# A change to a kernel

A Trainium2 kernel in Tile. Each change is traced through the code before it is run; then its result is given, and at the end why.

## The inputs

The reference program's inputs, by name, type and shape:

~~~text
x: float32 [1, 4096, 512]
ctx_1024: float32 [1, 3202, 512]
itok_BxS2_4_31999: int32 [1, 3202]
ctxb_2048x64: float32 [1, 3202, 64]
L0_xattn_A: float32 [64, 64]
L0_xattn_Bmat: float32 [512, 64]
L0_xattn_Cmat: float32 [64, 512]
L0_xattn_W_in: float32 [512, 512]
L0_xattn_b_in: float32 [512]
L0_xattn_W_qkv: float32 [1536, 512]
L0_xattn_b_qkv: float32 [1536]
L0_xattn_W_o: float32 [512, 512]
L0_xattn_b_o: float32 [512]
L0_xattn_W_prog: float32 [512, 64]
L0_xattn_b_prog: float32 [512]
L0_xattn_g1: float32 [512]
L0_xattn_beta1: float32 [512]
L0_xattn_g2: float32 [512]
L0_xattn_beta2: float32 [512]
~~~

## The kernel

This version passes the check below. Parts that the changes do not touch are left out, as marked.

~~~python
from contextlib import ExitStack
import concourse.bass as bass
import concourse.tile as tile
from concourse import mybir
from concourse.masks import make_identity
from concourse._compat import with_exitstack
F32 = mybir.dt.float32
BF16 = mybir.dt.bfloat16
I32 = mybir.dt.int32
AF = mybir.ActivationFunctionType
ALU = mybir.AluOpType
AX = mybir.AxisListType
PSUM = bass.MemoryType.PSUM
DRAM = bass.MemoryType.DRAM
T, S2, H, NH, HD, NS = 4096, 3202, 512, 8, 64, 64
P = 128
NC = H // P
NCH = 26
CK = 124
NDC = NCH // 2
GC = 4
QB = 512
# ... lines 23 to 29 stand in the diff
NCK = T // L // 2
TOL = 2.0**-21
def keys(c):
    return CK if c < GC else CK - 1
def key0(c):
    return c * (CK - 1) + min(c, GC)
@with_exitstack
def xattn_ssm_kernel(
    ctx: ExitStack,
    tc: tile.TileContext,
    x: bass.AP,
    ctx_in: bass.AP,
    ctxb: bass.AP,
    at: bass.AP,
    bmat: bass.AP,
    cmat: bass.AP,
    w_in: bass.AP,
    b_in: bass.AP,
    wqkv_t: bass.AP,
    b_qkv: bass.AP,
    wo_t: bass.AP,
    b_o: bass.AP,
    wprog_t: bass.AP,
    b_prog: bass.AP,
    g1: bass.AP,
    beta1: bass.AP,
    g2: bass.AP,
    beta2: bass.AP,
    out: bass.AP,
):
# ... lines 60 to 67 stand in the diff
    make_identity(nc, ident)
    ones = const.tile([P, HD], F32, name="ones")
    nc.vector.memset(ones, 1.0)
    neg_half = const.tile([P, 1], F32, name="neg_half")
    nc.gpsimd.memset(neg_half, -0.5)
    g1s = const.tile([P, NC], F32, name="g1s")
    be1s = const.tile([P, NC], F32, name="be1s")
    g2s = const.tile([P, NC], F32, name="g2s")
    be2s = const.tile([P, NC], F32, name="be2s")
    bqkv = const.tile([P, 3 * NC], F32, name="bqkv")
    for t, src in ((g1s, g1), (be1s, beta1), (g2s, g2), (be2s, beta2), (bqkv, b_qkv)):
        nc.sync.dma_start(t, src)
    wc = const.tile([P, NC, NS], F32, name="wc")
    bu = const.tile([P, 1], F32, name="bu")
    rowb = const.tile([P, H], F32, name="rowb")
    modb = const.tile([P, H], F32, name="modb")
    a_t = const.tile([P, P], F32, name="a_t")
    nc.vector.memset(a_t, 0.0)
    actx = ctx.enter_context(ExitStack())
    kv = actx.enter_context(tc.tile_pool(name="kv", bufs=1))
    wq = kv.tile([P, NC, H], F32, name="wq")
    wo = kv.tile([P, NC, H], F32, name="wo")
    ln = actx.enter_context(tc.tile_pool(name="ln", bufs=2))
    def normalize(xt, n, name, later=False):
        st = ln.tile([P, nc.vector.BN_STATS_DIM], F32, tag="st", name=f"st_{name}")
        nc.vector.bn_stats(st[:n], xt[:n])
        mv = ln.tile([P, nc.vector.BN_AGGR_DIM], F32, tag="mv", name=f"mv_{name}")
        nc.vector.bn_aggr(mv[:n], st[:n])
        ve = ln.tile([P, 1], F32, tag="ve", name=f"ve_{name}")
        nc.gpsimd.tensor_scalar(ve[:n], mv[:n, 1:2], EPS, None, ALU.add)
        rstd = ln.tile([P, 1], F32, tag="rstd", name=f"rstd_{name}")
        nc.gpsimd.tensor_tensor(rstd[:n], ve[:n], neg_half[:n], ALU.pow)
        nmr = ln.tile([P, 1], F32, tag="nmr", name=f"nmr_{name}")
        nc.gpsimd.tensor_scalar(
            nmr[:n], mv[:n, 0:1], rstd[:n], -1.0, ALU.mult, ALU.mult
        )
        def scaled():
            xh = ln.tile([P, H], F32, tag="xh", name=f"xh_{name}")
            nc.scalar.activation(
                xh[:n], xt[:n], AF.Identity, bias=nmr[:n], scale=rstd[:n]
            )
            return xh
        return scaled if later else scaled()
    def transposes(pool, tag, xh, n, name):
        tp = pool.tile([P, NC, P], F32, tag=tag, name=f"tp_{name}")
        for c in range(NC):
            nc.tensor.transpose(
                tp[:, c, :n], xh[:n, c * P : (c + 1) * P], ident[:n, :n]
            )
        return tp[:, :, :n]
    prep = ExitStack()
    kps = prep.enter_context(tc.tile_pool(name="kps", bufs=2, space=PSUM))
    wp = prep.enter_context(tc.tile_pool(name="wkv", bufs=1))
    cin = prep.enter_context(tc.tile_pool(name="cin", bufs=3))
    ctp = prep.enter_context(tc.tile_pool(name="cT", bufs=2))
    wk = wp.tile([P, NC, H], F32, name="wk")
    wv = wp.tile([P, NC, H], F32, name="wv")
    wsrc = wqkv_t.rearrange("(c p) o -> p c o", p=P)
    nc.scalar.dma_start(wk, wsrc[:, :, H : 2 * H])
    nc.scalar.dma_start(wv, wsrc[:, :, 2 * H : 3 * H])
    nc.scalar.dma_start(wq, wsrc[:, :, 0:H])
    nc.scalar.dma_start(wo, wo_t.rearrange("(c p) o -> p c o", p=P))
    bias = const.tile([P, 3 * NC], F32, name="bias")
    for k, w in ((1, wk), (2, wv), (0, wq)):
        pb = kps.tile([P, 512], F32, tag="t", name=f"pb_{k}")
        for o in range(NC):
            for i in range(NC):
                nc.tensor.matmul(
                    pb[:, o : o + 1],
                    w[:, i, o * P : (o + 1) * P],
                    be1s[:, i : i + 1],
                    start=(i == 0),
                    stop=(i == NC - 1),
                )
        nc.vector.tensor_tensor(
            bias[:, k * NC : (k + 1) * NC],
            pb[:, :NC],
            bqkv[:, k * NC : (k + 1) * NC],
            ALU.add,
        )
        for i in range(NC):
            nc.vector.tensor_scalar(
                w[:, i, :], w[:, i, :], g1s[:, i : i + 1], None, ALU.mult
            )
    nc.vector.tensor_scalar(bias[:, :NC], bias[:, :NC], HD**-0.5, None, ALU.mult)
    for g in range(0, NCH, GC):
        chunks = range(g, min(g + GC, NCH))
        k0 = key0(g)
        n_g = sum(keys(c) for c in chunks)
        ct = ctp.tile([P, NC, GC * CK], F32, tag="ct", name=f"ct_{g}")
        for c in chunks:
            n, o = keys(c), key0(c) - k0
            xt = cin.tile([CK, H], F32, tag="cx", name=f"cx_{c}")
            nc.sync.dma_start(xt[:n], ctx_in[key0(c) : key0(c) + n, :])
            xh = normalize(xt, n, f"c{c}")
            copy = nc.vector.tensor_copy if c % 2 else nc.scalar.copy
            copy(ct[:, :, o : o + n], transposes(kps, "t", xh, n, f"c{c}"))
            pv = kps.tile([P, 512], F32, tag="v", name=f"pv_{c}")
            for i in range(NC):
                nc.tensor.matmul(
                    pv[:n, :H],
                    ct[:, i, o : o + n],
                    wv[:, i, :],
                    start=(i == 0),
                    stop=(i == NC - 1),
                )
# ... lines 174 to 180 stand in the diff
            for i in range(NC):
                nc.tensor.matmul(
                    pk[:, :n_g],
                    wk[:, i, hp * P : (hp + 1) * P],
                    ct[:, i, :n_g],
                    start=(i == 0),
                    stop=(i == NC - 1),
                )
            ks = cin.tile([P, GC * CK], F32, tag="ks", name=f"ks_{g}_{hp}")
# ... lines 190 to 198 stand in the diff
    ps_s = lctx.enter_context(tc.tile_pool(name="ps_s", bufs=2, space=PSUM))
    ps_b = lctx.enter_context(tc.tile_pool(name="ps_b", bufs=1, space=PSUM))
    ps_o = lctx.enter_context(tc.tile_pool(name="ps_o", bufs=1, space=PSUM))
    with tc.tile_pool(name="prep", bufs=1) as pp:
        for k in (0, NS):
            nc.scalar.dma_start(a_t[k : k + NS, k : k + NS], at)
        win = pp.tile([P, NC, H], F32, name="win")
        nc.scalar.dma_start(win, w_in.rearrange("(c p) i -> p c i", p=P))
        bm = pp.tile([P, NC, NS], F32, name="bm")
        nc.scalar.dma_start(bm, bmat.rearrange("(c p) s -> p c s", p=P))
        bi = pp.tile([P, NC], F32, name="bi")
        nc.scalar.dma_start(bi, b_in)
        pb = ps_o.tile([P, 512], F32, tag="o", name="pb")
        for c in range(NC):
            nc.tensor.matmul(
                pb[:NS, 0:1], bm[:, c, :], bi[:, c : c + 1], start=(c == 0), stop=False
            )
        for i in range(NC):
            pw = ps_m.tile([P, 512], F32, tag="m", name=f"pw_{i}")
            for c in range(NC):
                nc.tensor.matmul(
                    pw[:, :NS],
                    win[:, c, i * P : (i + 1) * P],
                    bm[:, c, :],
                    start=(c == 0),
                    stop=(c == NC - 1),
                )
            nc.vector.tensor_copy(wc[:, i, :], pw[:, :NS])
        for i in range(NC):
            nc.tensor.matmul(
                pb[:NS, 0:1], wc[:, i, :], be2s[:, i : i + 1], start=False, stop=(i == NC - 1)
            )
        for k in (0, NS):
            nc.vector.tensor_copy(bu[k : k + NS], pb[:NS, 0:1])
        for i in range(NC):
            nc.vector.tensor_scalar(
                wc[:, i, :], wc[:, i, :], g2s[:, i : i + 1], None, ALU.mult
            )
        cb = pp.tile([CK, NCH, NS], F32, name="cb")
        a = GC * CK
        nc.scalar.dma_start(
            cb[:, :GC, :], ctxb[:a, :].rearrange("(c p) d -> p c d", p=CK)
        )
        nc.scalar.dma_start(
            cb[: CK - 1, GC:, :], ctxb[a:, :].rearrange("(c p) d -> p c d", p=CK - 1)
        )
        wp_t = pp.tile([NS, H], F32, name="wp_t")
        nc.scalar.dma_start(wp_t, wprog_t)
        bp = pp.tile([1, 2, H], F32, name="bp")
        nc.scalar.dma_start(bp[:, 0, :], b_prog)
        nc.scalar.dma_start(bp[:, 1, :], b_o.rearrange("(a h) -> a h", a=1))
        pm = ps_m.tile([P, 512], F32, tag="m", name="pm")
        for c in range(NCH):
            n = keys(c)
            nc.tensor.matmul(
                pm[:NS, 0:1],
                cb[:n, c, :],
                ones[:n, 0:1],
                start=(c == 0),
                stop=(c == NCH - 1),
            )
        mean = pp.tile([NS, 1], F32, name="mean")
        nc.vector.tensor_scalar(mean, pm[:NS, 0:1], 1.0 / S2, None, ALU.mult)
        ones_row = pp.tile([1, P], F32, name="ones_row")
        nc.vector.memset(ones_row, 1.0)
        def rows(dst, k, name, terms):
            pr = ps_m.tile([P, 512], F32, tag="m", name=f"pr_{name}")
            for i, (left, right) in enumerate(terms):
                nc.tensor.matmul(
                    pr[0:1, :], left, right, start=(i == 0), stop=(i == len(terms) - 1)
                )
            row = pp.tile([1, H], F32, name=f"row_{name}")
            nc.vector.tensor_tensor(row, pr[0:1, :], bp[:, k, :], ALU.add)
            pmod = ps_m.tile([P, 512], F32, tag="m", name=f"pmod_{name}")
            nc.tensor.matmul(pmod, ones_row, row, start=True, stop=True)
            nc.vector.tensor_copy(dst, pmod)
        rows(modb, 0, "mod", [(mean, wp_t)])
        rows(
            rowb,
            1,
            "o",
            [
                (bias[:, 2 * NC + c : 2 * NC + c + 1], wo[:, c, :])
                for c in range(NC)
            ],
        )
    xp_ = actx.enter_context(tc.tile_pool(name="xp", bufs=2))
    xnp = actx.enter_context(tc.tile_pool(name="xnp", bufs=2))
    qp = actx.enter_context(tc.tile_pool(name="qp", bufs=6))
# ... lines 288 to 366 stand in the diff
                        tp[:, a, b, :],
# ... lines 368 to 417 stand in the diff
                )
        if w["last"] and c in PE_SUMS:
            if c == PE_SUMS[0]:
                w["pd"] = ps_m.tile([P, 512], F32, tag="m", name=f"pd_{w['name']}")
            sums(w["pd"], t, n, c == PE_SUMS[0], False)
    def sums(pd, t, n, start, stop):
        for b in range(2):
            for a in range(2):
                nc.tensor.matmul(
                    pd[a * HD : (a + 1) * HD, :QU],
                    ones[:n],
                    t[:n, a, b, :],
# ... lines 430 to 439 stand in the diff
            nc.vector.reciprocal(
                rd[:, t * P : (t + 1) * P], w["pd"][:, t * P : (t + 1) * P]
# ... lines 442 to 472 stand in the diff
                rb[:, t * P : (t + 1) * P],
# ... lines 474 to 519 stand in the diff
            for c in range(NC):
# ... lines 521 to 622 stand in the diff
    outr = out.rearrange("(v c j) o -> v j c o", v=2, j=L)
    done = (NQB - 1) * QB // L - NCK
    rows = {}
    def fetch(v, j, c0, c1, name):
        if (v, j) not in rows or c0 == 0:
            rows[v, j] = tp_.tile([P, H], F32, tag="row", name=f"row_{name}_{v}_{j}", bufs=2 * L)
        t = rows[v, j][c0:c1]
        nc.sync.dma_start(t, x1r[v, j, c0:c1])
        if c0 == 0:
            nc.gpsimd.tensor_tensor(t, t, modb[:c1], ALU.add)
    tails = [project(NQB - 1, (t,), (tp_, NT, NT)) for t in range(NT)]
    for g in tails:
        next(g)
    for j in range(L):
        fetch(0, j, 0, NCK, "c")
        fetch(1, j, 0, done, "c")
    while tails:
        for g in list(tails):
            if next(g, None) is None:
                tails.remove(g)
    for j in range(L):
        fetch(1, j, done, NCK, "c")
    sp = tp_
    c2 = sp.tile([P, H], F32, name="c2")
    for k in (0, NS):
        nc.scalar.dma_start(c2[k : k + NS], cmat)
    a_half = sp.tile([P, P], F32, name="a_half")
    nc.vector.tensor_scalar(a_half, a_t, 0.5, None, ALU.mult)
    thp = ctx.enter_context(tc.tile_pool(name="thp", bufs=2))
    ps_z = ctx.enter_context(tc.tile_pool(name="ps_z", bufs=3, space=PSUM))
    ps_y = ctx.enter_context(tc.tile_pool(name="ps_y", bufs=3, space=PSUM))
    us = sp.tile([P, NCK], F32, name="us")
    nc.vector.memset(us[:, 0:1], 0.0)
    nc.vector.tensor_copy(us[:, 1:], u[:, L - 1, : NCK - 1])
    nc.vector.tensor_copy(us[NS:, 0:1], u[:NS, L - 1, NCK - 1 :])
    he = [sp.tile([P, NCK], F32, name=f"he{i}") for i in range(2)]
    h = sp.tile([P, L, NCK], F32, name="h")
    ok = sp.tile([P, NCK], F32, name="ok")
    def move(dst, t):
        nc.vector.tensor_copy(dst[:, 1:], t[:, : NCK - 1])
        nc.vector.tensor_copy(dst[NS:, 0:1], t[:NS, NCK - 1 :])
    def sweep(first, start, name, each=None):
        banks = {}
        for j in range(first, L):
            q = j // 4
            if q not in banks:
                z = ps_z.tile([P, 4, NCK], F32, tag="z", name=f"z_{name}_{q}")
                if q:
                    nc.tensor.matmul(
                        z, a_t, u[:, 4 * q - 1 : 4 * q + 3, :], start=True, stop=True
                    )
                else:
                    nc.tensor.matmul(z[:, 0, :], a_t, us, start=True, stop=True)
                    nc.tensor.matmul(
                        z[:, 1:, :], a_t, u[:, :3, :], start=False, stop=True,
                        skip_group_check=True,
                    )
                banks[q] = z
            zj = banks[q][:, j % 4, :]
            before = h[:, j - 1, :] if j > first else start
            if before is not None:
                nc.tensor.matmul(
                    zj, a_half, before, start=False, stop=True, skip_group_check=True
                )
            th = thp.tile([P, NCK], F32, tag="th", name=f"th_{name}_{j}")
            nc.scalar.activation(th, zj, AF.Tanh, scale=0.5)
            nc.vector.scalar_tensor_tensor(h[:, j, :], th, 1.0, zj, ALU.add, ALU.mult)
            if each is not None:
                each(j)
    def output(j, name):
        s = thp.tile([P, NCK], F32, tag="st", name=f"st_{name}_{j}")
        nc.vector.scalar_tensor_tensor(s, h[:, j, :], 0.5, u[:, j, :], ALU.mult, ALU.add)
        pys = []
        for v in range(2):
            r = slice(v * NS, (v + 1) * NS)
            py = ps_y.tile([P, H], F32, tag="y", name=f"py_{name}_{j}_{v}")
            pys.append(py)
            nc.tensor.matmul(py, s[r], c2[r], start=True, stop=True)
        for v, py in enumerate(pys):
            y = rows[v, j]
            nc.vector.tensor_tensor(y, py, y, ALU.add)
# ... lines 704 to 711 left out
    top = sp.tile([P, 1], F32, name="top")
    nc.vector.tensor_reduce(
        top, h[:, L - 1, :], AX.X, ALU.max, apply_absolute_value=True
    )
    nc.vector.tensor_scalar(top, top, TOL, None, ALU.mult)
    df = sp.tile([P, NCK], F32, name="df")
    move(he[0], h[:, L - 1, :])
    nc.vector.tensor_tensor(df, he[0], he[1], ALU.subtract)
    nc.vector.tensor_scalar(ok, df, top, None, ALU.is_le)
    nc.vector.tensor_scalar(df, df, -1.0, None, ALU.mult)
    nc.vector.tensor_scalar(df, df, top, None, ALU.is_le)
    nc.vector.tensor_tensor(ok, ok, df, ALU.mult)
    bad = sp.tile([P, 1], F32, name="bad")
    nc.vector.tensor_reduce(bad, ok, AX.X, ALU.add, negate=True)
    nc.vector.tensor_scalar(bad, bad, float(NCK), None, ALU.add)
    pbad = ps_y.tile([P, H], F32, tag="y", name="pbad")
# ... lines 728 to 763 left out
def kernel(**inputs):
# ... lines 765 to 771 left out
    for name, lay in _INS:
# ... lines 773 to 775 left out
        args.append(
            nc.dram_tensor(
                f"in_{name}_dram", a.shape, _mybir.dt.from_np(a.dtype), kind="ExternalInput"
            ).ap()
        )
    args.append(nc.dram_tensor("out_dram", (T, H), F32, kind="ExternalOutput").ap())
# ... lines 782 to 784 left out
    return r.results[0]["out_dram"].reshape(1, T, H)
~~~

## The check

Each version is built for the chip and then run in the instruction-level simulator with its race detector on. The run must end, and the outputs must be finite and agree with the reference within bounds. A version can fail by a data race, a semaphore race, a deadlock, NaN or inf, wrong values, a read of memory that it has not written, or a refusal by the build. The simulator fills memory that was never written with NaN and refuses most reads of bytes that still belong to an earlier tile. Tile gives a tile its slot at its first write; tiles of one tag take their slots in the order in which the code first writes them, while other ready work may be reordered; a deadlock over slots is found when the kernel is built.

## Change 1, to the kernel above

~~~diff
--- before.py
+++ after.py
@@ -23,7 +23,8 @@
 NQB = T // QB
 NT = QB // P
 QU = QB // 2
-LAG = 3
+NSL = -(-NDC // 2)
+LAG = 1
 EPS = 1e-5
 L = 16
 WARM = 8
@@ -60,8 +61,8 @@
     nc = tc.nc
     dram = ctx.enter_context(tc.tile_pool(name="dram", bufs=1, space=DRAM))
     x1d = dram.tile([T, H], F32, name="x1d")
-    kd = dram.tile([NC, NDC, P, 2 * CK], F32, name="kd")
-    vd = dram.tile([NC, NDC, CK, 2, P], F32, name="vd")
+    kd = dram.tile([NC, P, S2], F32, name="kd")
+    vd = dram.tile([NC, NSL, CK, GC, P], F32, name="vd")
     const = ctx.enter_context(tc.tile_pool(name="const", bufs=1))
     u = const.tile([P, L, NCK], F32, name="u")
     ident = const.tile([P, P], F32, name="ident")
@@ -174,7 +175,7 @@
             vs = cin.tile([CK, NC, P], F32, tag="vs", name=f"vs_{c}")
             nc.scalar.copy(vs[:n], pv[:n, :H])
             nc.sync.dma_start(
-                vd[:, c // 2, :n, c % 2, :].rearrange("h p d -> p h d"), vs[:n]
+                vd[:, c // GC, :n, c % GC, :].rearrange("h p d -> p h d"), vs[:n]
             )
         for hp in range(NC):
             pk = kps.tile([P, 512], F32, tag="k", name=f"pk_{g}_{hp}", bufs=3)
@@ -190,9 +191,7 @@
             nc.scalar.activation(
                 ks[:, :n_g], pk[:, :n_g], AF.Identity, bias=bias[:, NC + hp : NC + hp + 1]
             )
-            for c in chunks[::2]:
-                n, o = 2 * keys(c), key0(c) - k0
-                nc.sync.dma_start(kd[hp, c // 2, :, :n], ks[:, o : o + n])
+            nc.sync.dma_start(kd[hp, :, k0 : k0 + n_g], ks[:, :n_g])
     prep.close()
     ps_m = actx.enter_context(tc.tile_pool(name="ps_m", bufs=2, space=PSUM))
     lctx = ExitStack()
@@ -288,79 +287,91 @@
     accp = actx.enter_context(tc.tile_pool(name="accp", bufs=2))
     op = actx.enter_context(tc.tile_pool(name="op", bufs=6))
     small = actx.enter_context(tc.tile_pool(name="small", bufs=2))
-    kp = lctx.enter_context(tc.tile_pool(name="kp", bufs=NDC))
-    sp_ = lctx.enter_context(tc.tile_pool(name="sp_", bufs=NDC + LAG + 4))
+    kp = lctx.enter_context(tc.tile_pool(name="kp", bufs=4))
+    sp_ = lctx.enter_context(tc.tile_pool(name="sp_", bufs=NSL + LAG + 2))
     qt, o_t = {}, {}
     def queries(Q):
-        xns = []
-        for half in range(2):
-            xn = xnp.tile([P, NC, QU], F32, tag="xn", name=f"xn_{Q}_{half}")
-            xns.append(xn)
-            for t in range(NT // 2):
-                r = Q * QB + half * QU + t * P
-                xt = xp_.tile([P, H], F32, tag="x", name=f"x_{r}", bufs=3)
-                nc.sync.dma_start(xt, x[r : r + P, :])
-                yield False
-                scaled = normalize(xt, P, f"x{r}", later=True)
-                yield False
-                yield False
-                xh = scaled()
-                yield False
-                tp = transposes(ps_m, "m", xh, P, f"x{r}")
-                yield True
-                nc.scalar.copy(xn[:, :, t * P : (t + 1) * P], tp)
-                yield False
-                yield False
+        xns = [
+            xnp.tile([P, NC, QU], F32, tag="xn", name=f"xn_{Q}_{half}") for half in range(2)
+        ]
+        def load(t):
+            r = Q * QB + t * P
+            xt = xp_.tile([P, H], F32, tag="xq", name=f"x_{r}")
+            nc.sync.dma_start(xt, x[r : r + P, :])
+            return xt
+        xt = load(0)
+        yield "head"
+        for t in range(NT):
+            scaled = normalize(xt, P, f"x{Q}_{t}", later=True)
+            yield "head"
+            yield "head"
+            xh = scaled()
+            if t + 1 < NT:
+                xt = load(t + 1)
+            yield "pe"
+            tp = transposes(ps_m, "m", xh, P, f"x{Q}_{t}")
+            yield "head"
+            k = t % (NT // 2) * P
+            nc.scalar.copy(xns[t // (NT // 2)][:, :, k : k + P], tp)
         for hp in range(NC):
-            pq = ps_m.tile([P, 512], F32, tag="m", name=f"pq_{Q}_{hp}")
             for half in range(2):
+                yield "pe"
+                pq = ps_m.tile([P, QU], F32, tag="m", name=f"pq_{Q}_{hp}_{half}")
                 for i in range(NC):
                     nc.tensor.matmul(
-                        pq[:, half * QU : (half + 1) * QU],
+                        pq,
                         wq[:, i, hp * P : (hp + 1) * P],
                         xns[half][:, i, :],
                         start=(i == 0),
                         stop=(i == NC - 1),
                     )
-            yield True
-            t = qp.tile([P, QB], F32, tag="q", name=f"q_{Q}_{hp}")
-            nc.scalar.activation(
-                t, pq, AF.Identity, bias=bias[:, hp : hp + 1], scale=HD**-0.5
-            )
-            qt[Q, hp] = t
-            yield False
+                yield "head"
+                if half == 0:
+                    qt[Q, hp] = qp.tile([P, QB], F32, tag="q", name=f"q_{Q}_{hp}")
+                nc.scalar.activation(
+                    qt[Q, hp][:, half * QU : (half + 1) * QU],
+                    pq,
+                    AF.Identity,
+                    bias=bias[:, hp : hp + 1],
+                    scale=HD**-0.5,
+                )
+    def pairs(k):
+        return range(2 * (k % NSL), min(2 * (k % NSL) + 2, NDC))
+    def part(w, c):
+        return w["s"][c // 2][:, :, c % 2 * 2 : c % 2 * 2 + 2, :]
     def scores(w, c):
         n, q = keys(2 * c), w["q"]
         s = ps_s.tile([P, 2, 2, QU], F32, tag="s", name=f"s_{w['name']}_{c}")
         for b in range(2):
             for a in range(2):
                 r = slice(a * HD, (a + 1) * HD)
-                nc.tensor.matmul(
-                    s[:n, a, b, :],
-                    kts[(*w["at"][:2], c)][r, b * n : (b + 1) * n],
-                    q[r],
-                    start=True,
-                    stop=True,
-                )
-        t = sp_.tile([CK, 2, 2, QU], F32, tag="s", name=f"p_{w['name']}_{c}")
-        w["s"][c] = t
-        w["ps"] = s
-        nc.scalar.copy(t[:n], s[:n])
+                o = (c % 2 * 2 + b) * n
+                nc.tensor.matmul(
+                    s[:n, a, b, :], kts[w["i"], c // 2][r, o : o + n], q[r],
+                    start=True, stop=True,
+                )
+        w["ps"][c] = s
+    def keep(w, c):
+        n = keys(2 * c)
+        if c % 2 == 0:
+            w["s"][c // 2] = sp_.tile(
+                [CK, 2, 4, QU], F32, tag="s", name=f"p_{w['name']}_{c // 2}"
+            )
+        nc.scalar.copy(part(w, c)[:n], w["ps"][c][:n])
     def running(w, c):
-        n, s = keys(2 * c), w["ps"]
+        n, s = keys(2 * c), w["ps"].pop(c)
         if c == 0:
-            w["top"] = w["s"][0]
             return
-        before = w["top"]
+        before = w.get("top")
         if c == 1:
+            before = part(w, 0)
             w["top"] = accp.tile([CK, 2, 2, QU], F32, tag="top", name=f"top_{w['name']}")
         nc.vector.tensor_tensor(w["top"][:n], s[:n], before[:n], ALU.max)
-    def maximum(w):
-        m = small.tile([P, 2, 2], F32, tag="m", name=f"m_{w['name']}")
-        tps = []
+    def spread(w):
+        w["tt"] = []
         for t in range(2):
             tp = ps_m.tile([P, 2, 2, CK], F32, tag="m", name=f"tt_{w['name']}_{t}")
-            tps.append(tp)
+            w["tt"].append(tp)
             for a in range(2):
                 for b in range(2):
                     nc.tensor.transpose(
@@ -368,50 +379,59 @@
                         w["top"][:, a, b, t * P : (t + 1) * P],
                         ident[:CK, :CK],
                     )
-        yield
+    def reduce(w):
+        w["m"] = small.tile([P, 2, 2], F32, tag="m", name=f"m_{w['name']}")
         for t in range(2):
             nc.vector.tensor_reduce(
-                m[:, t, :], tps[t].rearrange("p a b k -> p a (b k)"), AX.X, ALU.max
-            )
-        yield
+                w["m"][:, t, :],
+                w["tt"][t].rearrange("p a b k -> p a (b k)"),
+                AX.X,
+                ALU.max,
+            )
+    def maximum(w):
         mb = ps_b.tile([P, 2, QU], F32, tag="b", name=f"mb_{w['name']}")
         w["mb"] = mb
         for t in range(2):
             for a in range(2):
                 nc.tensor.transpose(
                     mb[:CK, a, t * P : (t + 1) * P],
-                    m[:, t, a : a + 1].to_broadcast([P, CK]),
+                    w["m"][:, t, a : a + 1].to_broadcast([P, CK]),
                     ident,
                 )
-    def subtract(w, c):
-        n, t = keys(2 * c), w["s"][c]
+    def kept(w, k):
+        cs = pairs(k)
+        n, m = keys(2 * cs[0]), 2 * len(cs)
+        return w["s"][k % NSL][:n, :, :m, :], n, m
+    def subtract(w, k):
+        t, n, m = kept(w, k)
         nc.vector.tensor_tensor(
-            t[:n],
-            t[:n],
-            w["mb"][:n].unsqueeze(2).to_broadcast([n, 2, 2, QU]),
+            t,
+            t,
+            w["mb"][:n].unsqueeze(2).to_broadcast([n, 2, m, QU]),
             ALU.subtract,
         )
-    def weights(w, c):
-        n, t = keys(2 * c), w["s"][c]
-        nc.scalar.activation(t[:n], t[:n], AF.Exp)
-        if w["last"] and c in PE_SUMS:
-            return
-        before = w.get("acc")
-        if before is None:
-            w["acc"] = t
-            return
-        if c == 1:
-            w["acc"] = accp.tile([CK, 2, 2, QU], F32, tag="acc", name=f"acc_{w['name']}")
-        nc.gpsimd.tensor_tensor(w["acc"][:n], t[:n], before[:n], ALU.add)
+    def weights(w, k):
+        t, n, m = kept(w, k)
+        nc.scalar.activation(t, t, AF.Exp)
+        for c in pairs(k):
+            if c == 0 or w["last"] and c in PE_SUMS:
+                continue
+            before = w.get("acc")
+            if c == 1:
+                before = part(w, 0)
+                w["acc"] = accp.tile(
+                    [CK, 2, 2, QU], F32, tag="acc", name=f"acc_{w['name']}"
+                )
+            nc.gpsimd.tensor_tensor(w["acc"][:n], part(w, c)[:n], before[:n], ALU.add)
     def product(w, c):
-        n, t = keys(2 * c), w["s"].pop(c)
+        n, t = keys(2 * c), part(w, c)
         if c == 0:
             w["po"] = ps_o.tile([P, 2, QU], F32, tag="o", name=f"po_{w['name']}")
         for b in range(2):
             for a in range(2):
                 nc.tensor.matmul(
                     w["po"][a * HD : (a + 1) * HD, 0, :],
-                    vts[(*w["at"][:2], c)][:n, b, a * HD : (a + 1) * HD],
+                    vts[w["i"], c // 2][:n, c % 2 * 2 + b, a * HD : (a + 1) * HD],
                     t[:n, a, b, :],
                     start=(c == 0 and b == 0),
                     stop=(c == NDC - 1 and b == 1),
@@ -430,10 +450,14 @@
                     start=(start and b == 0),
                     stop=(stop and b == 1),
                 )
+    def output_of(w):
+        Q, hp, half = w["at"]
+        if half == 0:
+            o_t[Q, hp] = op.tile([P, QB], F32, tag="o", name=f"o_{Q}_{hp}")
+        w["o"] = o_t[Q, hp][:, half * QU : (half + 1) * QU]
+        nc.scalar.copy(w["o"], w["po"][:, 0, :])
     def finish_last(w):
-        Q, hp, half = w["at"]
-        o = o_t[Q, hp][:, half * QU : (half + 1) * QU]
-        nc.scalar.copy(o, w["po"][:, 0, :])
+        o = w["o"]
         sums(w["pd"], w["acc"], CK, False, True)
         rd = op.tile([P, QU], F32, tag="rd", name="rd_last", bufs=1)
         for t in range(2):
@@ -442,31 +466,25 @@
             )
         nc.vector.tensor_tensor(o, o, rd, ALU.mult)
     def finish(w):
-        Q, hp, half = w["at"]
-        name = w["name"]
-        if half == 0:
-            o_t[Q, hp] = op.tile([P, QB], F32, tag="o", name=f"o_{Q}_{hp}")
-        o = o_t[Q, hp][:, half * QU : (half + 1) * QU]
-        nc.scalar.copy(o, w["po"][:, 0, :])
-        acc = w["acc"]
+        name, acc, o = w["name"], w["acc"], w["o"]
         both = accp.tile([CK, 2, QU], F32, tag="both", name=f"both_{name}", bufs=1)
         nc.gpsimd.tensor_tensor(both, acc[:, :, 0, :], acc[:, :, 1, :], ALU.add)
-        yield False
-        yield False
+        yield "head"
+        yield "head"
+        yield "pe"
         pd = ps_m.tile([P, 2, 2, CK], F32, tag="m", name=f"pd_{name}")
         for t in range(2):
             for a in range(2):
                 nc.tensor.transpose(
                     pd[:, t, a, :], both[:, a, t * P : (t + 1) * P], ident[:CK, :CK]
                 )
-        yield True
+        yield "head"
         rd = small.tile([P, 2, 2], F32, tag="rd", name=f"rd_{name}")
         nc.vector.tensor_reduce(rd, pd, AX.X, ALU.add)
         nc.vector.reciprocal(rd, rd)
         wide = op.tile([P, 2, 2, HD], F32, tag="rd", name=f"wide_{name}", bufs=1)
         nc.scalar.copy(wide, rd.unsqueeze(3).to_broadcast([P, 2, 2, HD]))
-        yield False
-        yield False
+        yield "pe"
         rb = ps_m.tile([P, 512], F32, tag="m", name=f"rb_{name}")
         for t in range(2):
             nc.tensor.transpose(
@@ -474,46 +492,46 @@
                 wide[:, t].rearrange("p a d -> p (a d)"),
                 ident,
             )
-        yield True
+        yield "head"
         nc.vector.tensor_tensor(o, o, rb[:, :QU], ALU.mult)
-        yield False
-    def project(Q, tiles=range(NT), pools=None):
-        xp, n_x, n_t = pools or (xp_, 3, 1)
+    def project(Q, tiles, pools=None):
+        xp, n_x, n_t = pools or (xp_, 2, 1)
+        cols = [slice(k, k + QU) for k in (0, QU)] if pools is None else [slice(0, H)]
         for t in tiles:
             r = Q * QB + t * P
             xt = xp.tile([P, H], F32, tag="x", name=f"xr_{r}", bufs=n_x)
             nc.sync.dma_start(xt, x[r : r + P, :])
-            yield False
+            yield "head"
             nc.gpsimd.tensor_tensor(xt, xt, rowb, ALU.add)
-            pa = ps_m.tile([P, H], F32, tag="m", name=f"pa_{r}")
-            for c in range(NC):
-                nc.tensor.matmul(
-                    pa,
-                    o_t[Q, c][:, t * P : (t + 1) * P],
-                    wo[:, c, :],
-                    start=(c == 0),
-                    stop=(c == NC - 1),
-                )
-            yield True
             x1 = xp.tile([P, H], F32, tag="x1", name=f"x1_{r}")
-            nc.vector.tensor_tensor(x1, pa, xt, ALU.add)
+            for k in cols:
+                yield "pe"
+                pa = ps_m.tile([P, H], F32, tag="m", name=f"pa_{r}_{k.start}")[:, k]
+                for c in range(NC):
+                    nc.tensor.matmul(
+                        pa,
+                        o_t[Q, c][:, t * P : (t + 1) * P],
+                        wo[:, c, k],
+                        start=(c == 0),
+                        stop=(c == NC - 1),
+                    )
+                yield "head"
+                nc.vector.tensor_tensor(x1[:, k], pa, xt[:, k], ALU.add)
             scaled = normalize(x1, P, f"y{r}", later=True)
             xs = x1
             if Q == NQB - 1:
                 nc.gpsimd.tensor_tensor(xt, x1, modb, ALU.add)
                 xs = xt
-            yield False
-            yield False
-            yield False
+            yield "head"
+            yield "head"
             xh = scaled()
-            yield False
             nc.sync.dma_start(x1d[r : r + P, :], xs)
+            yield "pe"
             tp = transposes(ps_m, "m", xh, P, f"y{r}")
-            yield True
+            yield "head"
             xn = xp.tile([P, NC, P], F32, tag="xn2", name=f"xn2_{r}", bufs=n_t)
             nc.scalar.copy(xn, tp)
-            yield False
-            yield False
+            yield "pe"
             half, c0 = divmod(r // L, NCK)
             hs = slice(half * NS, (half + 1) * NS)
             pu = ps_m.tile([P, P], F32, tag="m", name=f"pu_{r}")
@@ -521,102 +539,107 @@
                 nc.tensor.matmul(
                     pu[hs], wc[:, c, :], xn[:, c, :], start=(c == 0), stop=(c == NC - 1)
                 )
-            yield True
-            nc.vector.tensor_scalar(
+            yield "head"
+            nc.scalar.activation(
                 u[hs, :, c0 : c0 + P // L].rearrange("s j c -> s c j"),
                 pu[hs].rearrange("s (c j) -> s c j", j=L),
-                bu[hs],
-                None,
-                ALU.add,
-            )
-            yield False
+                AF.Identity,
+                bias=bu[hs],
+            )
+        done_blocks.append(Q)
     kts, vts = {}, {}
-    def load_k(i, c):
-        Q, hp, half = units[i]
-        if half == 0:
-            t = kp.tile([P, 2 * CK], F32, tag="k", name=f"k_{Q}_{hp}_{c}")
-            n = 2 * keys(2 * c)
-            nc.sync.dma_start(t[:, :n], kd[hp, c, :, :n])
-            kts[Q, hp, c] = t
-    def load_v(i, c):
-        Q, hp, half = units[i]
-        if half == 0:
-            t = kp.tile([CK, 2, P], F32, tag="v", name=f"v_{Q}_{hp}_{c}")
-            n = keys(2 * c)
-            nc.sync.dma_start(t[:n], vd[hp, c, :n])
-            vts[Q, hp, c] = t
+    def load_k(k):
+        hp, n = units[k // NSL][1], keys(2 * pairs(k)[0]) * 2 * len(pairs(k))
+        t = kp.tile([P, 4 * CK], F32, tag="k", name=f"k_{k}")
+        k0 = key0(4 * (k % NSL))
+        nc.sync.dma_start(t[:, :n], kd[hp, :, k0 : k0 + n])
+        kts[k // NSL, k % NSL] = t
+    def load_v(k):
+        hp, n, m = units[k // NSL][1], keys(2 * pairs(k)[0]), 2 * len(pairs(k))
+        t = kp.tile([CK, 4, P], F32, tag="v", name=f"v_{k}")
+        nc.sync.dma_start(t[:n, :m], vd[hp, k % NSL, :n, :m])
+        vts[k // NSL, k % NSL] = t
     units = [(Q, hp, half) for Q in range(NQB) for hp in range(NC) for half in range(2)]
-    steps = [(i, c) for i in range(len(units)) for c in range(NDC)]
-    AHEAD = 4
+    NU = len(units)
+    AHEAD = 2
     PE_SUMS = range(2, NDC, 2)
-    ws, first, rest = {}, [], []
-    held = {}
-    def at(k):
-        if 0 <= k < len(steps):
-            return ws[steps[k][0]], steps[k][1]
-    def background(more=True):
-        for k, g in enumerate((first, rest)):
-            for again in range(2):
-                if not g or not (more or held.get(k)):
-                    break
-                was = held.get(k)
-                held[k] = next(g[0], None)
-                if held[k] is None:
-                    g.pop(0)
-                    continue
-                if not was:
-                    break
+    ws, done_blocks = {}, []
+    beside = {k: [] for k in ("finish", "a", "b", "queries")}
+    turn = ["a", "b", "queries"]
+    waits = {}
+    def advance(k, what):
+        if not beside[k] or waits.get(k, "head") != what:
+            return False
+        waits[k] = next(beside[k][0], None)
+        if waits[k] is None:
+            beside[k].pop(0)
+            waits.pop(k)
+        return True
+    def unit(k):
+        return ws[k // NSL] if 0 <= k < NU * NSL else None
     for _ in queries(0):
         pass
     with tc.manual_schedule():
-        for g in range(AHEAD):
-            load_k(*steps[g])
-        for g in range(len(steps) + NDC + LAG + 2):
-            b = g - NDC - LAG
-            if g + AHEAD < len(steps):
-                load_k(*steps[g + AHEAD])
-            if 0 <= b + AHEAD < len(steps):
-                load_v(*steps[b + AHEAD])
-            if g < len(steps):
-                i, c = steps[g]
+        for k in range(AHEAD):
+            load_k(k)
+        for g in range(NU * NSL + NSL + LAG + 1):
+            e, v = g - NSL - LAG, g - NSL - LAG - 1
+            kind = g % NSL
+            if g + AHEAD < NU * NSL:
+                load_k(g + AHEAD)
+            if 0 <= v + AHEAD < NU * NSL:
+                load_v(v + AHEAD)
+            for k in beside:
+                advance(k, "head")
+            if g < NU * NSL and kind == 0:
+                i = g // NSL
                 Q, hp, half = units[i]
-                if c == 0:
-                    ws[i] = dict(
-                        name=f"{Q}_{hp}_{half}", at=units[i], s={}, last=i == len(units) - 1,
-                        q=qt[Q, hp][:, half * QU : (half + 1) * QU],
-                    )
-                    if (hp, half) == (1, 1) and Q + 1 < NQB:
-                        rest.append(queries(Q + 1))
-            now, prev, sub, exp, mul = at(g), at(g - 1), at(b), at(b - 1), at(b - 2)
-            ends = {k: at(g - k)[0] for k in (1, 2, 3) if at(g - k) and at(g - k)[1] == NDC - 1}
-            if 3 in ends and sub:
-                subtract(*sub)
-            if prev:
-                running(*prev)
-            if exp:
-                weights(*exp)
-            if now:
-                scores(*now)
-            if 3 not in ends and sub:
-                subtract(*sub)
-            if 2 in ends:
-                next(ends[2]["max"])
-            if mul:
-                product(*mul)
-                if mul[0]["last"] and mul[1] == NDC - 1:
-                    finish_last(mul[0])
-                elif mul[1] == NDC - 1:
-                    first.append(finish(mul[0]))
-                    if mul[0]["at"][1:] == (NC - 1, 1):
-                        rest.insert(0, project(mul[0]["at"][0]))
-            if 3 in ends:
-                next(ends[3]["max"], None)
-            background(more=1 not in ends)
-            if 1 in ends:
-                ends[1]["max"] = maximum(ends[1])
-                next(ends[1]["max"])
-        while first or rest:
-            background()
+                ws[i] = dict(
+                    i=i, name=f"{Q}_{hp}_{half}", at=units[i], s={}, ps={}, last=i == NU - 1,
+                    q=qt[Q, hp][:, half * QU : (half + 1) * QU],
+                )
+                if (hp, half) == (0, 0) and Q + 1 < NQB:
+                    beside["queries"].append(queries(Q + 1))
+            w, we, wv = unit(g), unit(e), unit(v)
+            if w:
+                for c in pairs(g):
+                    scores(w, c)
+            if we:
+                subtract(we, e)
+            ended = unit(g - NSL) if kind == 0 else None
+            if ended:
+                spread(ended)
+                reduce(ended)
+            if w:
+                for c in pairs(g):
+                    keep(w, c)
+                for c in pairs(g):
+                    running(w, c)
+            if wv:
+                for c in pairs(v):
+                    product(wv, c)
+                if NDC - 1 in pairs(v):
+                    output_of(wv)
+            if we:
+                weights(we, e)
+            if wv and NDC - 1 in pairs(v):
+                if wv["last"]:
+                    finish_last(wv)
+                else:
+                    beside["finish"].append(finish(wv))
+                    if wv["at"][1:] == (NC - 1, 1):
+                        for k in range(2):
+                            beside["ab"[k]].append(project(wv["at"][0], range(k, NT, 2)))
+            if ended:
+                maximum(ended)
+            if kind:
+                advance("finish", "pe")
+                for k in turn:
+                    if advance(k, "pe"):
+                        turn.remove(k)
+                        turn.append(k)
+                        break
+        assert not any(beside.values())
     lctx.close()
     tp_ = ctx.enter_context(tc.tile_pool(name="tp_", bufs=1))
     x1r = x1d.rearrange("(v c j) o -> v j c o", v=2, j=L)
~~~

### Trace

1. The diff in its own order.
- `NSL` = 7 is new and `LAG` goes from 3 to 1.
- DRAM `kd` becomes [4, 128, 3202] and `vd` becomes [4, 7, 124, 4, 128], with new writers.
- `kp` goes to 4 bufs and `sp_` to NSL + LAG + 2 = 10.
- `queries`: tag `xq`, generator yields "head"/"pe", `pq` per half, `q` tiles written half by half.
- `scores`, `keep`, `running`: two chunk pairs per slab tile.
- `spread`, `reduce`, `maximum`: `ps_m` tag m, `ps_b`.
- `subtract`, `weights`, `product`, `output_of`, `finish`: slab views, `ps_o`, `op`.
- `project`: two column halves, two streams, the `u` write moves to ScalarE.
- `load_k`, `load_v` and the driver loop are rewritten; `queries(Q + 1)` is appended at `(0, 0)` instead of `(1, 1)`.

2. DRAM indices. `key0` gives 0, 496, 988, ..., and key0(24) = 24*123 + 4 = 2956. The last group has 246 keys, ending at 3202 = S2. `load_k` for slab 6 takes `keys(24) * 2 * 1` = 246 from 2956; slab 0 takes 496, slab 1 takes 492. `vd[:, c // GC, :n, c % GC, :]` at c = 25 is slab 6, column 1, and `load_v` reads `:m` = 2 there. Every byte read was written.

3. Rows 123. Is a row of `top` or `acc` left unwritten? c = 1 has keys(2) = 124, so both are first written over 124 rows; later pairs update 123. `before = part(w, 0)` follows `keep(w, 0)` in the same iteration. Closed.

4. `sp_` slots. A slab tile is first written by `keep` in iteration g and last read by `product` in iteration g + 9. At `keep` in g the live slabs are g-9 to g, ten tiles, and bufs is 10. Slab g-10 was read for the last time in g-1. In bytes, 10*8192 equals the former 20*4096. `kp` holds three of four tiles at most. Closed.

5. PSUM. `ps_s` has two tiles of 4 KiB, four banks; `ps_m` two, `ps_b` one, `ps_o` one: eight. Each `ps_m` tile of a side stream is read at the next "head", before `spread` takes both slots, and `reduce` follows at once. In one iteration at most `finish` and one member of `turn` take a tile. `maximum` in iteration 7U+7 comes after `subtract(we, e)` of the previous unit's last slab (e = 7U-1). Closed. During the last unit its `pd` holds one slot from slab 1; `finish` of the unit before takes only one at a time from the other, so the free slot suffices.

6. `qp` has `bufs=6`, unchanged, and each block needs four `q` tiles. `queries(0)` fills four slots: q_0_0 to q_0_3. q_1_0 and q_1_1 take the last two. q_1_2 needs q_0_0 released, and q_1_3 needs q_0_1 released. The readers are the score matmuls, `q[r]`. Unit 0 covers g = 0-6, unit 1 g = 7-13, unit 2 g = 14-20, unit 3 g = 21-27. So q_0_0 is last read at g = 13, and q_0_1 at g = 27. Question: when does `queries(1)` first write q_1_3?

7. By hand, with Q = 0, when streams a and b are empty so `queries` gets every "pe" turn at `if kind:` (none at g = 7, 14, 21).
- g=0: `beside["queries"].append(queries(Q + 1))`, after the heads.
- g=1: load(0). g=2: normalize. g=3: second "head". g=4: `scaled`, then the transposes in the same iteration.
- g=5: copy, normalize t=1. g=6: head. g=7: `scaled`, no pe turn. g=8: transposes.
- g=9: copy, normalize t=2. g=10: head. g=11: `scaled`, transposes.
- g=12: copy, normalize t=3. g=13: head. g=14: `scaled`, no pe turn. g=15: transposes.
- g=16: copy; matmuls hp 0 half 0.
- g=17: activation first writes q_1_0; matmuls hp 0 half 1.
- g=18: activation; hp 1 half 0. g=19: activation first writes q_1_1; hp 1 half 1.
- g=20: activation; hp 2 half 0.
- g=21: activation first writes q_1_2, taking the slot of q_0_0 (free after g=13); no pe turn.
- g=22: hp 2 half 1. g=23: activation; hp 3 half 0.
- g=24: activation first writes q_1_3, the eighth tile over six slots.

8. At g = 24 the slot of q_0_1 is not free: unit 3 has run slabs 0-2 only, and its scores of g = 24 to 27 are emitted later, since `advance(k, "head")` precedes `scores(w, c)`. The other slots hold q_0_2, q_0_3, q_1_0, q_1_1 and q_1_2, all still to be read.

So the ScalarE activation waits for PE scores up to g = 27. Those scores write `ps_s`, two tiles, freed by `keep` (`nc.scalar.copy`) and `running`. Those copies stand behind the waiting activation on the same engine. The Trainium skill's PSUM page states that the ScalarE queue is strict FIFO. PE can write the two score tiles of g = 24 and no more; the copies never run. That is a cycle.

9. Could the scheduler move the activation later? The loop stands under `tc.manual_schedule()`, whose name and placement mean that the written order is kept. Its implementation is not printed, which leaves a little doubt. In the former code `queries` was appended at `(1, 1)`, when q_0_0 was already past its last read and q_0_1 was in its last unit; the move to `(0, 0)` removed that margin.

10. Later places. Two `project` streams share `xn2` with `n_t` = 1. Stream a copies into `xn2` at a head, and its `pu` matmul needs a pe turn. If b is given a transpose turn in between, b's copy waits for a's matmul emitted after it. The `ln` tags have bufs=2 and now serve three streams, each holding `rstd` and `nmr` across heads. Both are further possible cycles, met only from g = 65, after the first block's project starts.

11. New operands. The `u` write becomes a ScalarE activation from PSUM to SBUF with a [64, 1] bias, which is legal. `pa_...[:, k]` stays in one bank. `running` reads one PSUM and one SBUF input. No refusal appears.

12. Weighing. The q_1_3 slot cycle at g = 24 follows from printed counts on the written order and comes before the possible ones of step 10. A slot cycle is found when the kernel is built. The forecast is a deadlock over the `q` slots.

Verdict before the run: it deadlocks (chance of passing: 5 in 100).

### Result

The version deadlocked.

~~~text
DeadlockException: Deadlock detected!
Tile q_1_3_2232 (needed by I-2233, InstActivation from kernel.py::331) is waiting for a slot of tag 'q' of pool 'qp' (bufs=6); all of that tag's slots are held by q_0_1_1389, q_0_2_1402, q_0_3_1415, q_1_0_1952, q_1_1_2037, q_1_2_2109.
Tile k_29_2342 (needed by I-2343, InstDMACopy from kernel.py::555) is waiting for a slot of tag 'k' of pool 'kp' (bufs=4); all of that tag's slots are held by k_25_2188, k_26_2228, k_27_2266, k_28_2303.
Tile s_0_1_1_8_2271 (needed by I-2272, InstMatmult from kernel.py::349) is waiting for a slot of tag 's' of pool 'ps_s' (bufs=2); all of that tag's slots are held by s_0_1_1_6_2234, s_0_1_1_7_2239.
If the tiles on a line above must be live at the same time, raise bufs= for their tag or give some of them another tag.
  line 805, in kernel: with _tile.TileContext(nc) as tc:
~~~

## Trying a fix

Steps 6 to 8 found it: q_1_3 waits for a slot of 'q' in 'qp' (bufs=6), still held by q_0_1, while s_0_1_1_8 and k_29 wait behind it. Starting `queries` at `(1, 1)` cures it; step 10's shared tags get the missing slots.

~~~diff
--- before.py
+++ after.py
@@ -89,5 +89,5 @@
     wq = kv.tile([P, NC, H], F32, name="wq")
     wo = kv.tile([P, NC, H], F32, name="wo")
-    ln = actx.enter_context(tc.tile_pool(name="ln", bufs=2))
+    ln = actx.enter_context(tc.tile_pool(name="ln", bufs=3))
     def normalize(xt, n, name, later=False):
         st = ln.tile([P, nc.vector.BN_STATS_DIM], F32, tag="st", name=f"st_{name}")
@@ -496,5 +496,5 @@
         nc.vector.tensor_tensor(o, o, rb[:, :QU], ALU.mult)
     def project(Q, tiles, pools=None):
-        xp, n_x, n_t = pools or (xp_, 2, 1)
+        xp, n_x, n_t = pools or (xp_, 2, 2)
         cols = [slice(k, k + QU) for k in (0, QU)] if pools is None else [slice(0, H)]
         for t in tiles:
@@ -599,5 +599,5 @@
                     q=qt[Q, hp][:, half * QU : (half + 1) * QU],
                 )
-                if (hp, half) == (0, 0) and Q + 1 < NQB:
+                if (hp, half) == (1, 1) and Q + 1 < NQB:
                     beside["queries"].append(queries(Q + 1))
             w, we, wv = unit(g), unit(e), unit(v)
~~~

Started at g = 21, `queries(1)` writes q_1_3 long after q_0_1 is last read at g = 27, and q_1_0 before g = 56. Two `xn2` slots serve two projects; three `ln` slots serve three streams. They add about 4 KiB per partition, less than the roughly 10 KiB that `kp` gave back. Left-out tail tiles or a further hidden cycle remain the risk, so a pass is likely but not certain. Chance of passing: 81 in 100.

The patched version passed the check.

The run confirms that the patched version builds and passes (it was not run on a chip). The patch cures the fault, but it gives up starting `queries` at `(0, 0)`, and so its overlap with units 0 to 2 of a block. The added `xn2` and `ln` slots were not tested alone, so "the missing slots" is unproven. Another place to mend is `bufs` of `qp`, at a cost in SBUF; no run tried it.

## Why change 1 failed

The rule is slot arithmetic, from the code and the message: a new tile of a full tag can be written only after the last use of the tile whose slot it takes, and, where the written order is kept as under `tc.manual_schedule()` here, neither that use nor any instruction which it needs may stand behind the waiting write on the same engine.

Before the change the append stood at `(1, 1)`, after the last read of a block's first `q` tile and at the start of the second tile's last unit. That margin protected the same six slots.

On a chip. The build stops while the instructions are being ordered, so no program exists and nothing reaches a chip.

The trace in hindsight. The forecast was right, and by the true cause: steps 6 to 8 decided it, and their counts hold.

Step 4 is false in "`kp` holds three of four tiles at most": the message lists four holders, k_25 to k_28, because loads run ahead of the blocked scores.

Step 9 rested on a guess about `tc.manual_schedule()`; the result supports it. Step 10's possible `xn2` and `ln` cycles were not shown by any run: the build stopped before them, and the patched version gives both more slots.

To carry over. When a background producer's start is moved earlier, count the iteration of each first write into its pool tag against the last use of the tile whose slot it must take. Then check whether the waiting instruction stands, on its own engine, before that use or before any instruction that it needs, here the score copies.
